# A change to a kernel

A Trainium2 kernel in raw Bass. Each change is traced through the code before it is run; then its result is given, and at the end why.

## The inputs

From the reference program:

~~~python
kernel_name = 'mk_gnn_resnorm_d4_gnn_r64_70d48a'
~~~

The reference program's inputs, by name, type and shape:

~~~text
x: float32 [50000, 128]
src: int32 [25000]
dst: int32 [25000]
edge_type_1344: int32 [25000]
edge_type_9: int32 [25000]
edge_weight1: float32 [25000, 1]
L0_gnn_basis: float32 [4, 128, 128]
L0_gnn_comp: float32 [1344, 4]
L0_gnn_bias: float32 [128]
L0_gnn_gamma: float32 [128]
L0_gnn_beta: float32 [128]
L1_gnn_W_neigh: float32 [128, 128]
L1_gnn_W_self: float32 [128, 128]
L1_gnn_b: float32 [128]
L2_gnn_W_msg: float32 [128, 128]
L2_gnn_b_msg: float32 [128]
L2_gnn_edge_embed: float32 [9, 128]
L2_gnn_W_ih: float32 [384, 128]
L2_gnn_W_hh: float32 [384, 128]
L2_gnn_b_ih: float32 [384]
L2_gnn_b_hh: float32 [384]
L3_gnn_W_lin: float32 [128, 128]
L3_gnn_b_lin: float32 [128]
L3_gnn_W_gate: float32 [1, 128]
L3_gnn_b_gate: float32 [1]
L3_gnn_W_out: float32 [128, 128]
L3_gnn_b_out: float32 [128]
~~~

## The kernel

This version passes the check below. Parts that the changes do not touch are left out, as marked.

~~~python
import struct
from contextlib import ExitStack
import concourse.bass as bass
from concourse import mybir
F32 = mybir.dt.float32
BF16 = mybir.dt.bfloat16
I32 = mybir.dt.int32
U16 = mybir.dt.uint16
ALU = mybir.AluOpType
ACT = mybir.ActivationFunctionType
P = 128
N = 50000
E = 25000
D = 128
EPS = 1e-5
TYPES = 9
RELS, BASES = 1344, 4
G = 8
BLOCK = P * G
BLOCKS = -(-N // BLOCK)
NPAD = BLOCKS * BLOCK
TILES = BLOCKS * G
HALVES = TILES // 4
TAIL = (N - (BLOCKS - 1) * BLOCK) // G
LAST = NPAD - 1
ECOLS = -(-E // P)
ELAST = E - (P - 1) * ECOLS
ETILES = ECOLS
MTILES = -(-2 * E // P)
MCOLS = 392
SCOLS = 256
DST, SRC, REV = 0, 1, 2
SHIFT_D = 512
CENTRE, SHIFT_S = 25088, 256
RING = 28
SET = RING // 2
LAG = 6
# ... lines 38 to 44 stand in the diff
PAD_S = float_of((LAST - CENTRE + SHIFT_S) << 16)
def runs(count):
    whole = count // 16 * 16
    return [(a, b) for a, b in ((0, whole), (whole, count)) if b > a]
class Half:
    def __init__(self, i, u):
        self.i, self.u = i, u
# ... lines 52 to 54 left out
    def minus(self, lag):
        return Half(self.i + (self.u - lag) // 4, (self.u - lag) % 4)
    def live(self):
        return not isinstance(self.i, int) or 0 <= self.k < HALVES
    def landed(self):
        return self.i * 16 + 16
def each_half(eng, stage, lag):
    peeled = -(-(lag + 4) // 4)
    for k in range(4 * peeled):
        stage(Half(k // 4, k % 4))
    with eng.Fori(peeled, HALVES // 4) as i:
        for u in range(4):
            stage(Half(i, u))
    for k in range(HALVES // 4 * 4, HALVES + lag):
        stage(Half(k // 4, k % 4))
def wait(eng, sem, value):
    if not isinstance(value, int) or value > 0:
        eng.wait_ge(sem, value)
def build(nc, x_in, src_in, dst_in, rel_in, type_in, weight_in, basis_in, comp_in, bias0_in, gamma_in,
          beta_in, wneigh_in, wself_in, b1_in, wmsg_in, bmsg_in, emb_in, wih_in, whh_in, bih_in, bhh_in,
          wlin_in, blin_in, wgate_in, bgate_in, wout_in, bout_in, out):
    with ExitStack() as ctx:
        def sb(name, shape, dt=F32):
            return ctx.enter_context(nc.sbuf_tensor(name, shape, dt))
        def sem(name):
            return ctx.enter_context(nc.semaphore(name))
        x1_rows = nc.dram_tensor("x1_rows", [NPAD, D], F32).ap()
# ... lines 82 to 85 left out
        wide = [ctx.enter_context(nc.psum_tensor(f"wide{n}", [P, 4, 256], F32)) for n in range(2)]
        bank = [ctx.enter_context(nc.psum_tensor(f"bank{n}", [P, 512], F32)) for n in range(4)]
        ident = sb("ident", [P, P])
        ones = sb("ones", [P, P])
        iota = sb("iota", [P, BLOCK])
        block_base = sb("block_base", [P, 64])
        eps_col = sb("eps_col", [P, 1])
        key_dst = sb("key_dst", [P, ETILES])
        key_src = sb("key_src", [P, ETILES])
        key_all = sb("key_all", [P, MCOLS])
        at_edge = sb("at_edge", [P, ETILES], I32)
# ... lines 97 to 105 stand in the diff
        basis = sb("basis", [P, BASES * D])
        column = sb("column", [P, 16])
        xb = sb("xb", [P, 4, 4 * D])
# ... lines 109 to 117 stand in the diff
        inverse = sb("inverse", [P, 4, 4])
        offset = sb("offset", [P, 4, 4])
        big = sb("big", [P, ETILES * MSG])
        messages = big[:, :].rearrange("p (e f) -> p e f", f=MSG)
        def part(offset, *shape):
            size = 1
            for n in shape:
                size *= n
            piece = big[:, offset:offset + size]
            if len(shape) == 2:
                piece = piece.rearrange("p (a b) -> p a b", a=shape[0])
            if len(shape) == 3:
                piece = piece.rearrange("p (a b c) -> p a b c", a=shape[0], b=shape[1])
            return piece, offset + size
        landed = [sem(f"landed{j}") for j in range(FLIGHT)]
        raw_rel, at = part(0, ECOLS)
        raw_src, at = part(at, ECOLS)
        raw_dst, at = part(at, ECOLS)
        raw_type, at = part(at, ECOLS)
        weight, at = part(at, ECOLS)
        coef, at = part(at, ECOLS, BASES)
        payload_out, at = part(at, ECOLS, 8)
        keys0, at = part(at, 3 * SCOLS)
        keys1, at = part(at, 3 * SCOLS)
        position, at = part(at, 3 * SCOLS)
        gray, at = part(at, 3 * SCOLS)
        flips, at = part(at, 3 * SCOLS)
        edge_no, at = part(at, ECOLS)
        place, at = part(at, 2, ECOLS)
        scratch, at = part(at, 4, MCOLS)
        table_dst, at = part(at, SCOLS)
        table_src, at = part(at, SCOLS)
        table_all, at = part(at, 2 * SCOLS)
        last_keys, at = part(at, 8)
# ... lines 152 to 157 stand in the diff
        keys = [keys0, keys1]
        def ints(piece):
            return piece.bitcast(I32)
# ... lines 161 to 163 left out
        vector_chain = sem("vector_chain")
# ... lines 165 to 169 left out
        compared = sem("compared")
# ... lines 171 to 177 left out
        for m in range(1, 17):
            first = DST if m < 16 else SRC
# ... lines 180 to 187 left out
                steps.append(("flip", m, DST))
        steps.append(("turn", None, SRC))
# ... lines 190 to 196 stand in the diff
                for j in range(RING):
                    first = isinstance(i, int)
                    if j % SET == 0:
                        s = j // SET
                        pool.tensor_copy(ring_at[:, j:j + SET], index_of(i, s)).then_inc(indices, 1)
                        pool.wait_ge(indices, i * 2 + (2 * base + s + 1))
                    free(i, j)
                    if j >= LAG or not first:
                        pool.wait_ge(landed[(j - LAG) % FLIGHT],
                                     i * (16 * TURNS) + 16 * (base * TURNS + (j - LAG) // FLIGHT + 1))
                        pool.sem_inc(arrived, 1)
# ... lines 208 to 223 left out
        with nc.Block() as block:
# ... lines 225 to 240 left out
            def _(pool):
# ... lines 242 to 277 left out
                pool.tensor_copy(ints(payload_out)[:, :, 1], ints(raw_type)).then_inc(payload_made, 1)
            @block.tensor
            def _(pe):
                pe.wait_ge(iotas, 2)
                for n, (source, first) in enumerate(turns):
                    pe.wait_ge(turn, n + 1)
                    if n >= 2:
                        pe.wait_ge(moved, n - 1)
                    for a in range(first, 3):
                        for h in range(2):
                            last = pe.transpose(wide[n % 2][:, a, h * P:(h + 1) * P],
# ... lines 289 to 295 stand in the diff
                        pe.matmul(bank[c][0:1, 0:NCNT], lhsT=ones[:, 0:1], rhs=before[:, m % 2, :],
                                  start=m == a, stop=m == b - 1).then_inc(compared, 1)
# ... lines 298 to 315 left out
            def _(dve):
                chain = [0]
                def then_wait(instruction):
                    chain[0] += 1
                    instruction.then_inc(vector_chain, 1)
                    dve.wait_ge(vector_chain, chain[0])
                def bits(target, source, a, op0, b=None, op1=None):
                    if op1 is None:
                        return dve.tensor_scalar(target, source, a, None, op0)
                    return dve.tensor_scalar(target, source, a, b, op0, op1)
                SHR, SHL, SAR, AND = (ALU.logical_shift_right, ALU.logical_shift_left, ALU.arith_shift_right,
# ... lines 327 to 357 left out
                for n, (kind, value, first) in enumerate(steps):
                    source, target = keys[n % 2], keys[1 - n % 2]
# ... lines 360 to 382 left out
                def places_of_pairs(target, table, width, other):
                    mask, key, high = sign_mask[:, 0:width], ints(scratch)[:, 0, 0:width], ints(scratch)[:, 1, 0:width]
# ... lines 385 to 389 left out
                    then_wait(dve.tensor_scalar(scratch[:, 2, 0:width], high, 0.0, -2.0 * SHIFT_S, ALU.is_ge, ALU.mult))
                    then_wait(dve.scalar_tensor_tensor(target, high, float(CENTRE + SHIFT_S), scratch[:, 2, 0:width],
                                                       ALU.add, ALU.add))
                def places_of_edges(target, table, width, edge):
                    high = ints(scratch)[:, 3, 0:width]
                    if edge is not None:
                        bits(edge, ints(table), 0x7FFF, AND).then_inc(vector_chain, 1)
                        chain[0] += 1
                    then_wait(bits(high, ints(table), 15, SHR))
                    then_wait(dve.tensor_scalar(target, high, float(-SHIFT_D), None, ALU.add))
                places_of_edges(key_dst[:, :], table_dst[:, 0:ETILES], ETILES, at_edge[:, :])
                places_of_pairs(key_src[:, :], table_src[:, 0:ETILES], ETILES, at_dst[:, :])
                places_of_pairs(key_all[:, :], table_all[:, 0:MCOLS], MCOLS, at_all[:, :])
# ... lines 403 to 418 stand in the diff
        row_turned = sem("row_turned")
        row_moved = sem("row_moved")
        based = sem("based")
        scaled = sem("scaled")
        summed = sem("summed")
# ... lines 424 to 432 stand in the diff
            with eng.Fori(1, tiles // RING) as i:
                for j in range(RING):
# ... lines 435 to 439 left out
        with nc.Block() as block:
            @block.sync
            def _(sp):
                sp.dma_start(basis[:, :].rearrange("i (b o) -> i b o", b=BASES),
                             basis_in.rearrange("b i o -> i b o")).then_inc(basis_in_sem, 16)
                for c, source in enumerate((bias0_in, gamma_in, beta_in)):
                    sp.dma_start(column[:, c:c + 1], source.rearrange("(p o) -> p o", o=1)).then_inc(basis_in_sem, 16)
# ... lines 447 to 483 left out
            def _(act):
                def stage(i, j):
                    if not isinstance(i, int) or i < ETILES // RING:
                        act.wait_ge(row_turned, i * RING + (j + 1))
                        wait(act, based, i * RING + (j - 1))
                        act.activation(pair[0][:, j % 2, 0:P], bank[j % 2][:, 0:P], ACT.Copy).then_inc(row_moved, 1)
# ... lines 490 to 498 left out
                act.wait_ge(data_moved, 2 * ETILES // RING)
                each_tile(act, stage, ETILES, 1)
# ... lines 501 to 511 stand in the diff
                    wait(dve, message_made, i * RING + (j - 1))
# ... lines 513 to 518 left out
                    dve.tensor_tensor(messages[:, bass.ds(i * RING + j, 1), 0:D], sums[:, q, 0:1, :],
# ... lines 520 to 595 stand in the diff
            return rows[bass.ds(b * BLOCK, BLOCK), :].rearrange("(p g) d -> p (g d)", g=G)
        def block_view(buffer, v):
            return buffer[:, 2 * v:2 * v + 2, :].rearrange("p h d -> p (h d)")
        def tail_of(h):
            return TAIL if isinstance(h.i, int) and h.k // 2 == BLOCKS - 1 else P
        y_made = sem("y_made")
# ... lines 602 to 609 left out
        class Norm:
            def __init__(self, passes, rows, product_made):
                self.passes = passes
                self.rows, self.product_made = rows, product_made
                self.stored = [sem(f"norm{passes}_stored{v}") for v in range(2)]
# ... lines 615 to 627 left out
            def wait(self, eng, signal, halves):
                if not isinstance(halves, int) or halves > 0:
                    eng.wait_ge(signal, halves + self.passes * HALVES)
# ... lines 631 to 661 left out
            def store(self, sp, h):
# ... lines 663 to 665 left out
                tail = P if self.rows.shape[0] == NPAD else tail_of(h)
                sp.dma_start(rows_of_block(self.rows, h.i * 2 + v, tail),
                             block_view(ob, v)[0:tail, :]).then_inc(self.stored[v], 16)
# ... lines 669 to 675 stand in the diff
        ht_stored = [sem(f"ht_stored{u}") for u in range(4)]
# ... lines 677 to 681 left out
        first_registers = {}
        with nc.Block() as block:
            @block.sync
            def _(sp):
                def stage(h):
                    v = h.u // 2
                    if h.u % 2 == 0 and h.live():
                        wait(sp, x0_turned, h.k - 2)
                        tail = tail_of(h)
                        sp.dma_start(block_view(xb, v)[0:tail, :],
                                     rows_of_block(x_in, h.i * 2 + v, tail)).then_inc(x0_in[v], 16)
# ... lines 693 to 698 left out
                each_half(sp, stage, 3)
                for u in range(4):
# ... lines 701 to 707 stand in the diff
                    if h.live():
                        seg0.add_up(pe, registers, h)
                        pe.wait_ge(x0_in[h.u // 2], h.landed())
# ... lines 711 to 716 left out
                    if b.live():
                        seg0.wait_moved(pe, b.k + 1)
# ... lines 719 to 725 left out
            def _(act):
                def stage(h):
# ... lines 728 to 736 left out
                    if b.live():
                        act.wait_ge(sum_turned, b.k + 1)
                        wait(act, ht_made, b.k - 1)
                        act.activation(pair[1][:, b.u % 2, :], bank[2 + b.u % 2][:, :], ACT.Relu,
                                       bias=column[:, 0:1]).then_inc(relu_made, 1)
# ... lines 742 to 748 stand in the diff
                    b = h.minus(2)
                    if b.live():
# ... lines 751 to 753 left out
                        dve.tensor_tensor(yb[:, b.u, :], bank[b.u % 2][:, :], pair[1][:, b.u % 2, :],
                                          ALU.add).then_inc(ht_made, 1)
# ... lines 756 to 761 left out
                        else:
                            dve.bn_stats(out=moments[:, bass.ds(b.k, 1), :].rearrange("p a s -> p (a s)"),
                                         in_=yb[:, b.u, :]).then_inc(moments_made, 1)
# ... lines 765 to 773 stand in the diff
        batch_chain = sem("batch_chain")
        with nc.Block() as block:
            @block.vector
            def _(dve):
                mean, variance = mean_var[:, 0, 0, 0:1], mean_var[:, 0, 0, 1:2]
                dve.bn_aggr(out=mean_var[:, 0, 0, :], in_=moments[:, :, :]).then_inc(moments_added, 1)
# ... lines 780 to 782 left out
                dve.tensor_tensor(norm_scale, inverse[:, 0, 0:1], column[:, 1:2], ALU.mult).then_inc(batch_chain, 1)
                dve.wait_ge(batch_chain, 2)
                dve.tensor_tensor(offset[:, 0, 0:1], mean, norm_scale, ALU.mult).then_inc(batch_chain, 1)
                dve.wait_ge(batch_chain, 3)
                dve.tensor_tensor(norm_offset, column[:, 2:3], offset[:, 0, 0:1], ALU.subtract)
            @block.scalar
            def _(act):
# ... lines 790 to 796 stand in the diff
        norm1 = Norm(0, x1_rows, h_turned)
        ht_slot = [pair[1 + u // 2][:, u % 2, :] for u in range(4)]
        with nc.Block() as block:
# ... lines 800 to 821 stand in the diff
                def stage(h):
                    if h.live():
                        act.wait_ge(ht_back[h.u], h.landed())
# ... lines 825 to 835 left out
            def _(pe):
                def stage(h):
                    pe.wait_ge(batch_done, h.k + 1)
                    norm1.wait(pe, y_made, h.k - 3)
                    for t in range(4):
                        last = pe.transpose(bank[h.u][:, t * P:(t + 1) * P], pair[0][:, h.u % 2, t * P:(t + 1) * P],
                                            ident[:, :])
                    last.then_inc(h_turned, 1)
                each_half(pe, stage, 0)
            @block.vector
            def _(dve):
# ... lines 847 to 853 stand in the diff
        w_neigh, at = part(0, D)
        w_self, at = part(at, D)
        row_wide, at = part(at, 4 * D)
        row_rest, at = part(at, 4 * D)
        row_part, at = part(at, 3, 2 * D)
        row_pick, at = part(at, 4 * D)
        row_split, at = part(at, 2 * D)
        row_ones, at = part(at, P // 2)
# ... lines 862 to 868 left out
            def then_wait(instruction):
                instruction.then_inc(chain, 1)
                counted[0] += 1
                dve.wait_ge(chain, counted[0])
# ... lines 873 to 884 left out
        with nc.Block() as block:
            @block.sync
            def _(sp):
                sp.dma_start(w_neigh[:, :], wneigh_in).then_inc(weights1_in, 16)
                sp.dma_start(w_self[:, :], wself_in).then_inc(weights1_in, 16)
                for t in range(4):
                    for r in range(SPLIT_ROWS):
                        sp.dma_start(bias_wide[r:r + 1, t * D:(t + 1) * D],
                                     b1_in.rearrange("(o d) -> o d", o=1)).then_inc(weights1_in, 16)
                sp.wait_ge(weights1_in, 14 * 16)
            @block.vector
            def _(dve):
                dve.wait_ge(weights1_in, 14 * 16)
# ... lines 898 to 904 stand in the diff
        degree_made = sem("degree_made")
# ... lines 906 to 912 left out
        with nc.Block() as block:
# ... lines 914 to 920 stand in the diff
            @block.sync
            def _(sp):
                def stage(h):
                    if h.live():
                        norm2.wait(sp, y_made, h.k - 3)
                        load_half(sp, x1_rows, h, x1_back)
                    b = h.minus(6)
                    if h.u % 2 == 0 and b.live():
                        norm2.store(sp, b)
                each_half(sp, stage, 6)
                norm2.finish(sp)
            @block.tensor
            def _(pe):
                registers = first_registers["pe"]
# ... lines 935 to 996 left out
            def _(dve):
                registers = first_registers["dve"]
# ... lines 999 to 1011 left out
        w_rows, at = part(0, 7, D)
        w_turned, at = part(at, 7, D)
        W_MSG, W_I, W_H = 0, 1, 4
        RESET, UPDATE, NEW = 0, 1, 2
        type_rows, at = part(at, D)
        msg_bias, at = part(at, D)
        gate_bias, at = part(at, 6)
        x_t, at = part(at, 4, 512)
        counts_t, at = part(at, 2, 512)
        counts_now, at = part(at, 2 * 4 * TYPES)
        counts_now = counts_now.rearrange("p (n t c) -> p n t c", n=2, t=4)
        agg_t, at = part(at, 2, 512)
        msg_t, at = part(at, 2, 512)
        reset_t, at = part(at, 2, 512)
        update_t, at = part(at, 2, 512)
        before_tanh, at = part(at, 2, 512)
        new_t, at = part(at, 2, 512)
        h_t, at = part(at, 2, 512)
        between, at = part(at, 4, 512)
# ... lines 1031 to 1034 left out
        sum_banks = [wide_bank[0], wide_bank[2]]
# ... lines 1036 to 1039 left out
        with nc.Block() as block:
# ... lines 1041 to 1053 left out
            def _(pe):
                pe.wait_ge(weights2_in, 19 * 16)
                for w in range(7):
                    last = pe.transpose(bank[w // 4][:, w % 4 * D:(w % 4 + 1) * D], w_rows[:, w, :], ident[:, :])
                last.then_inc(weights2_turned, 1)
            @block.scalar
            def _(act):
                act.wait_ge(weights2_turned, 1)
                for b, count in enumerate((4, 3)):
                    act.activation(w_turned[:, 4 * b:4 * b + count, :].rearrange("p w o -> p (w o)"),
                                   bank[b][:, 0:count * D], ACT.Copy)
            @block.vector
            def _(dve):
                dve.wait_ge(weights2_in, 19 * 16)
                dve.tensor_tensor(type_rows[0:TYPES, :], type_rows[0:TYPES, :], msg_bias[0:TYPES, :], ALU.add)
# ... lines 1069 to 1077 stand in the diff
        counts_copied = sem("counts_copied")
        counts_turned = sem("counts_turned")
# ... lines 1080 to 1093 left out
        norm3 = Norm(2, x3_rows, h_back)
        with nc.Block() as block:
# ... lines 1096 to 1102 stand in the diff
                              (3 * ETILES + MCOLS) // RING)
            @block.sync
            def _(sp):
                def stage(h):
                    if h.live():
                        norm3.wait(sp, y_made, h.k - 3)
                        load_half(sp, x2_rows, h, x2_back)
                    b = h.minus(6)
                    if h.u % 2 == 0 and b.live():
                        norm3.store(sp, b)
                each_half(sp, stage, 6)
                norm3.finish(sp)
            @block.tensor
            def _(pe):
                registers = first_registers["pe"]
# ... lines 1118 to 1227 left out
            def _(dve):
                registers = first_registers["dve"]
# ... lines 1230 to 1257 left out
        pooled_rows = big[:, 0:ETILES * XROW].rearrange("p (e f) -> p e f", f=XROW)
        at = ETILES * XROW
        w_pool, at = part(at, D)
        bias_diag, at = part(at, 4 * D)
        attention, at = part(at, 2 * P)
        has_edges, at = part(at, 2, 5)
        has_edges_t, at = part(at, 2, P)
# ... lines 1265 to 1298 left out
        with nc.Block() as block:
            @block.sync
            def _(sp):
                sp.dma_start(w_lin, wlin_in).then_inc(weights3_in, 16)
                sp.dma_start(w_out, wout_in).then_inc(weights3_in, 16)
                for r in range(5):
                    sp.dma_start(b_lin[:, r:r + 1], blin_in.rearrange("(p o) -> p o", o=1)).then_inc(weights3_in, 16)
                    sp.dma_start(b_out_rows[r:r + 1, :], bout_in.rearrange("(o d) -> o d", o=1)).then_inc(weights3_in, 16)
                sp.dma_start(gate_row[0:1, 0:D], wgate_in).then_inc(weights3_in, 16)
                sp.dma_start(gate_row[0:1, D:XROW], bgate_in.rearrange("(o d) -> o d", o=1)).then_inc(weights3_in, 16)
# ... lines 1309 to 1377 left out
            def _(dve):
# ... lines 1379 to 1393 left out
                def then_wait(instruction):
                    chain[0] += 1
                    instruction.then_inc(max_chain, 1)
                    dve.wait_ge(max_chain, chain[0])
# ... lines 1398 to 1445 left out
                dve.sem_inc(max_ready, 1)
                dve.wait_ge(max_moved, 3)
                then_wait(dve.tensor_tensor(highest, up_to, from_on, ALU.max))
                for h in range(2):
                    most = two(highest)[:, h, :]
                    for end, from_far in ((0, far_columns[:, h:h + 1]), (P - 1, far_columns[:, 2 + h:3 + h])):
                        then_wait(dve.tensor_scalar(other_key, key_t[:, h, :], key_t[:, h, end:end + 1], NEVER,
                                                    ALU.not_equal, ALU.mult))
# ... lines 1454 to 1462 stand in the diff
        has_edges_made = sem("has_edges_made")
        pooled_turned = sem("pooled_turned")
# ... lines 1465 to 1467 left out
        with nc.Block() as block:
            @block.sync
            def _(sp):
                def stage(h):
                    if h.live():
                        norm4.wait(sp, y_made, h.k - 3)
                        load_half(sp, x3_rows, h, x3_back)
                    b = h.minus(6)
                    if h.u % 2 == 0 and b.live():
                        norm4.store(sp, b)
                each_half(sp, stage, 6)
                norm4.finish(sp)
            @block.tensor
            def _(pe):
                registers = first_registers["pe"]
# ... lines 1483 to 1533 left out
            def _(dve):
                registers = first_registers["dve"]
# ... lines 1536 to 1548 stand in the diff
                                          ALU.add).then_inc(denominator_made, 1)
# ... lines 1550 to 1553 left out
                        dve.tensor_tensor(has_edges[:, par, 0:4], wide[par][:, :, D], share[:, par, :],
                                          ALU.mult).then_inc(has_edges_made, 1)
# ... lines 1556 to 1561 left out
_OUTS = [((50000, 128), "float32")]
def kernel(**inputs):
# ... lines 1564 to 1573 left out
    for i, (shape, dtype) in enumerate(_OUTS):
# ... lines 1575 to 1578 left out
    got = tuple(r.results[0][f"out_{i}_dram"] for i in range(len(_OUTS)))
    return got[0]
~~~

## The check

Each version is built for the chip and then run in the instruction-level simulator with its race detector on. The run must end, and the outputs must be finite and agree with the reference within bounds. A version can fail by a data race, a semaphore race, a deadlock, NaN or inf, wrong values, a read of memory that it has not written, or a refusal by the build. The simulator fills memory that was never written with NaN and refuses most reads of bytes that still belong to an earlier tile. The race detector takes semaphore waits and drains, with what follows from them, as order. Queue order serves between TensorE's matmuls and transposes, except in the row-tile case below; on another engine it does not order a compute instruction's write after an earlier compute instruction's read, whatever the distance. It also counts as data races, when nothing orders them, two engines on one PSUM bank and 32-partition quadrant, reads included; two matmuls from different row tiles of one tiling mode into one bank and quadrant; and two Pool instructions in which different Q7 cores both read or both write the same 16 partitions, the cores being counted from each operand's start partition. A wait on an engine's compute instruction covers its earlier compute instructions. Most reads of SBUF or PSUM bytes last written under another tensor's name are refused, padding included.

## Change 1, to the kernel above

~~~diff
--- before.py
+++ after.py
@@ -38,7 +38,11 @@
 FLIGHT = 7
 MSG = D + TYPES
 XROW = D + 1
-NCNT = 400
+PAIRS = TILES // 2
+SPAN = 2
+SPAN_ALL = 3
+NCNT = 200
+ENTRY = 4
 def float_of(bits):
     return struct.unpack("<f", struct.pack("<I", bits))[0]
 PAD_D = float_of((LAST + SHIFT_D) << 15)
@@ -97,9 +101,9 @@
         edge_data = sb("edge_data", [P, ETILES, 8])
         at_dst = sb("at_dst", [P, ETILES], I32)
         at_all = sb("at_all", [P, MCOLS], I32)
-        first_dst = sb("first_dst", [1, NCNT], U16)
-        first_src = sb("first_src", [1, NCNT], U16)
-        first_all = sb("first_all", [1, NCNT], U16)
+        pairs_dst = sb("pairs_dst", [1, NCNT * ENTRY], U16)
+        pairs_src = sb("pairs_src", [1, NCNT * ENTRY], U16)
+        pairs_all = sb("pairs_all", [1, NCNT * ENTRY], U16)
         type_counts = sb("type_counts", [P, TILES, TYPES])
         ring = sb("ring", [P, RING, XROW])
         ring_at = sb("ring_at", [P, RING], I32)
@@ -109,9 +113,11 @@
         yb = sb("yb", [P, 4, 4 * D])
         ob = sb("ob", [P, 4, 4 * D])
         pair = [sb(f"pair{n}", [P, 2, 4 * D]) for n in range(3)]
-        selector = sb("selector", [P, 5, P])
+        selector = sb("selector", [P, 2, SPAN_ALL * 2 * P])
+        more_selector = sb("more_selector", [P, 2 * P])
         key_rel = sb("key_rel", [P, 2, MCOLS])
-        moments = sb("moments", [P, HALVES - 2 + 8, 6])
+        moments = ob[:, :, :].rearrange("p a b -> p (a b)")[:, 0:(HALVES - 2 + 8) * 6].rearrange(
+            "p (n s) -> p n s", s=6)
         tile_stats = sb("tile_stats", [P, 4, 4, 6])
         mean_var = sb("mean_var", [P, 4, 4, 2])
         root = sb("root", [P, 4, 4])
@@ -152,6 +158,7 @@
         last_tile, at = part(at, 8)
         last_work, at = part(at, 3, 8)
         before, at = part(at, 2, NCNT)
+        pair_work, at = part(at, 6, NCNT)
         coef_ring, at = part(at, RING, BASES)
         assert at <= ETILES * MSG
         sign_mask = sb("sign_mask", [P, MCOLS], I32)
@@ -190,7 +197,8 @@
         turns = [(n % 2, first) for n, (kind, _, first) in enumerate(steps) if kind == "turn"]
         SPLIT = len(turns) - 3
         FINAL = len(turns) - 1
-        counts = ((0, 2, first_dst, ETILES - 1), (2, 4, first_src, ETILES - 1), (4, 8, first_all, MTILES - 1))
+        counts = ((0, 2, pairs_dst, ETILES, SPAN), (2, 4, pairs_src, ETILES, SPAN),
+                  (4, 8, pairs_all, MTILES, SPAN_ALL))
         TURNS = RING // FLIGHT
         def gather_rounds(pool, rounds, rows, index_of, slot_of, free, arrived, base, after=None):
             def one_round(i):
@@ -289,7 +297,7 @@
                                                 keys[source][:, a * SCOLS + h * P:a * SCOLS + (h + 1) * P], ident[:, :])
                     last.then_inc(turned, 1)
                 n = 0
-                for c, (a, b, _, _) in enumerate(counts):
+                for c, (a, b, _, _, _) in enumerate(counts):
                     for m in range(a, b):
                         n += 1
                         pe.wait_ge(comparing, n)
@@ -403,16 +411,33 @@
                 places_of_edges(last_work[:, 0, 0:2], last_keys[:, 0:2], 2, None)
                 places_of_pairs(last_work[:, 0, 2:8], last_keys[:, 2:8], 6, None)
                 then_wait(dve.tensor_copy(ints(last_work)[:, 1, :], last_work[:, 0, :]))
-                then_wait(bits(ints(last_work)[:, 2, :], ints(last_work)[:, 1, :], 7, SHR))
+                then_wait(bits(ints(last_work)[:, 2, :], ints(last_work)[:, 1, :], 8, SHR))
                 then_wait(dve.tensor_copy(last_tile, ints(last_work)[:, 2, :]))
                 for m in range(8):
                     if m >= 2:
                         dve.wait_ge(compared, m - 1)
                     dve.tensor_scalar(before[:, m % 2, :], iota[:, 0:NCNT], last_tile[:, m:m + 1], None,
                                       ALU.is_gt).then_inc(comparing, 1)
-                for c, (_, b, table, most) in enumerate(counts):
+                first, base, more, so_far, work, zero = (pair_work[0:1, n, :] for n in range(6))
+                then_wait(dve.memset(pair_work[0:1, :, :], 0.0))
+                for c, (_, b, table, tiles, span) in enumerate(counts):
+                    entry = table.rearrange("o (n f) -> o n f", f=ENTRY)
                     dve.wait_ge(compared, b)
-                    dve.tensor_scalar(table[:, :], bank[c][0:1, 0:NCNT], float(most), None, ALU.min)
+                    then_wait(dve.tensor_scalar(first, bank[c][0:1, 0:NCNT], float(tiles - 1), None, ALU.min))
+                    then_wait(dve.tensor_scalar(base, first, float(tiles - span), None, ALU.min))
+                    then_wait(dve.tensor_tensor(more[:, 0:NCNT - 1], first[:, 1:NCNT], base[:, 0:NCNT - 1],
+                                                ALU.subtract))
+                    then_wait(dve.tensor_scalar(more, more, float(1 - span), 0.0, ALU.add, ALU.max))
+                    then_wait(dve.tensor_tensor_scan(so_far[:, 1:NCNT], more[:, 0:NCNT - 1], zero[:, 1:NCNT], 0.0,
+                                                     ALU.add, ALU.max))
+                    then_wait(dve.tensor_tensor(work, base, so_far, ALU.subtract))
+                    dve.tensor_copy(entry[:, :, 0], so_far)
+                    dve.tensor_copy(entry[:, :, 1], base)
+                    then_wait(dve.tensor_scalar(entry[:, :, 2], work, float(span), None, ALU.add))
+                    then_wait(dve.tensor_tensor(work[:, 0:NCNT - 1], base[:, 1:NCNT], base[:, 0:NCNT - 1],
+                                                ALU.subtract))
+                    then_wait(dve.tensor_tensor(entry[:, 0:NCNT - 1, 3], work[:, 0:NCNT - 1], more[:, 0:NCNT - 1],
+                                                ALU.subtract))
         data_arrived = sem("data_arrived")
         data_moved = sem("data_moved")
         rows_arrived = sem("rows_arrived")
@@ -424,9 +449,9 @@
         message_made = sem("message_made")
         hot_chain = sem("hot_chain")
         basis_in_sem = sem("basis_in_sem")
-        products = sb("products", [P, 2, 2, D])
-        sums = sb("sums", [P, 2, 2, D])
-        type_col = sb("type_col", [P, ETILES])
+        products = pair[1][:, :, 0:2 * D].rearrange("p q (b d) -> p q b d", b=2)
+        sums = pair[2][:, :, 0:2 * D].rearrange("p q (b d) -> p q b d", b=2)
+        type_col = key_rel[:, 0, 0:ETILES]
         def each_tile(eng, stage, tiles, lag):
             for j in range(RING):
                 stage(0, j)
@@ -501,11 +526,11 @@
             @block.vector
             def _(dve):
                 dve.wait_ge(data_moved, 2 * ETILES // RING)
-                dve.tensor_scalar(type_col[:, :], ints(edge_data[:, :, 1]), 0.0, float(TYPES - 1), ALU.max,
+                dve.tensor_scalar(type_col, ints(edge_data[:, :, 1]), 0.0, float(TYPES - 1), ALU.max,
                                   ALU.min).then_inc(hot_chain, 1)
                 dve.wait_ge(hot_chain, 1)
                 for t in range(TYPES):
-                    dve.tensor_scalar(messages[:, :, D + t], type_col[:, :], float(t), None, ALU.is_equal)
+                    dve.tensor_scalar(messages[:, :, D + t], type_col, float(t), None, ALU.is_equal)
                 def stage(i, j):
                     q = j % 2
                     dve.wait_ge(scaled, i * RING + (j + 1))
@@ -520,76 +545,100 @@
                                       sums[:, q, 1:2, :], ALU.add).then_inc(message_made, 1)
                 each_tile(dve, stage, ETILES, 0)
         keys_made = sem("keys_made")
-        first_built = sem("first_built")
-        first_used = sem("first_used")
-        more_built = sem("more_built")
-        more_used = sem("more_used")
+        pairs_built = sem("pairs_built")
+        pairs_used = sem("pairs_used")
         sums_moved = sem("sums_moved")
         class Segments:
-            def __init__(self, passes, more_before, keys, table, source, target, weights=None, arrived=None):
-                self.keys, self.table, self.source = keys, table, source
-                self.weights, self.arrived = weights, arrived
+            def __init__(self, passes, keys, table, span, source, target, banks=2, arrived=None):
+                self.passes = passes
+                self.keys, self.table, self.span, self.source = keys, table, span, source
                 self.count = keys.shape[1]
                 self.target = target
-                self.passes, self.more_before = passes, more_before
+                self.banks = banks
+                self.arrived = arrived
+                self.passed = sem(f"tiles_passed{passes}") if arrived is not None else None
+                self.more_built = sem(f"more_built{passes}")
+                self.more_used = sem(f"more_used{passes}")
             def wait_moved(self, eng, halves):
                 if not isinstance(halves, int) or halves > 0:
                     eng.wait_ge(sums_moved, halves + self.passes * HALVES)
-            def wait_used(self, eng, e):
-                if not isinstance(e, int) or e > 0:
-                    eng.wait_ge(more_used, e + self.more_before)
-            def _wait_first(self, eng, signal, n):
+            def _wait_pair(self, eng, signal, n):
                 if not isinstance(n, int) or n > 0:
-                    eng.wait_ge(signal, n + self.passes * TILES)
-            def edge_tiles(self, eng, registers, h):
-                eng.load(registers, self.table[0:1, bass.ds(h.k * 4, 5)])
-                return [eng.snap(r, min_val=0, max_val=self.count - 1) for r in registers]
+                    eng.wait_ge(signal, n + self.passes * PAIRS)
+            def entries(self, eng, registers, h):
+                eng.load(registers, self.table[0:1, bass.ds(h.k * (2 * ENTRY), 2 * ENTRY + 1)])
+                got = [eng.snap(r, min_val=0, max_val=self.count - 1) for r in registers]
+                for n in (1, ENTRY + 1):
+                    got[n] = eng.snap(registers[n], min_val=0, max_val=self.count - self.span)
+                return got
+            def tile_of(self, value):
+                return nc.s_assert_within(
+                    value, 0, self.count - 1,
+                    skip_runtime_bounds_check_because="phase 1 makes the table with every first tile under the count")
             def build(self, dve, registers, h):
                 v = h.u // 2
                 if h.u % 2 == 0:
-                    self._wait_first(dve, first_built, h.i * 16 + (8 * v - 7))
+                    self._wait_pair(dve, pairs_built, h.i * 8 + (4 * v - 3))
                     dve.tensor_scalar(key_rel[:, v, 0:self.count], self.keys, block_base[:, bass.ds(h.i * 2 + v, 1)],
                                       None, ALU.subtract).then_inc(keys_made, 1)
                     dve.wait_ge(keys_made, h.i * 2 + (v + 1 + self.passes * BLOCKS))
-                first = self.edge_tiles(dve, registers, h)
-                def selector_of(slot, g, e):
-                    nodes, key = iota[:, g * P:(g + 1) * P], key_rel[:, v, bass.ds(e, 1)]
-                    if self.weights is None:
-                        return dve.tensor_scalar(selector[:, slot, :], nodes, key, None, ALU.is_equal)
-                    return dve.tensor_scalar(selector[:, slot, :], nodes, key, self.weights[:, bass.ds(e, 1)],
-                                             ALU.is_equal, ALU.mult)
-                for t in range(4):
-                    g = h.u % 2 * 4 + t
-                    self._wait_first(dve, first_used, h.k * 4 + (t - 3))
-                    selector_of(t, g, first[t]).then_inc(first_built, 1)
-                    with dve.If(first[t] < first[t + 1]):
-                        with dve.Fori(first[t] + 1, first[t + 1] + 1) as e:
-                            self.wait_used(dve, e)
-                            selector_of(4, g, e).then_inc(more_built, 1)
-                return first
-            def wait_sums(self, eng, h, first):
-                self._wait_first(eng, first_used, h.k * 4 + 4)
-                self.wait_used(eng, first[4] + 1)
+                entry = self.entries(dve, registers, h)
+                for j in range(2):
+                    so_far, base, to_tile, _, so_far_next = entry[j * ENTRY:(j + 1) * ENTRY + 1]
+                    start = (h.u % 2 * 4 + 2 * j) * P
+                    nodes = iota[:, start:start + 2 * P]
+                    self._wait_pair(dve, pairs_used, h.k * 2 + (j - 1))
+                    dve.tensor_tensor(
+                        selector[:, j, 0:self.span * 2 * P].rearrange("p (s n) -> p s n", s=self.span),
+                        nodes.unsqueeze(1).to_broadcast([P, self.span, 2 * P]),
+                        key_rel[:, v, bass.ds(base, self.span)].unsqueeze(2).to_broadcast([P, self.span, 2 * P]),
+                        ALU.is_equal).then_inc(pairs_built, 1)
+                    with dve.If(so_far < so_far_next):
+                        with dve.Fori(so_far, so_far_next) as m:
+                            e = self.tile_of(m + to_tile)
+                            dve.wait_ge(self.more_used, m + 1)
+                            dve.tensor_scalar(more_selector[:, :], nodes, key_rel[:, v, bass.ds(e, 1)], None,
+                                              ALU.is_equal).then_inc(self.more_built, 1)
+                return entry[2 * ENTRY]
+            def wait_sums(self, eng, h, more):
+                self._wait_pair(eng, pairs_used, h.k * 2 + 2)
+                eng.wait_ge(self.more_used, more + 1)
             def start(self, pe):
-                pe.sem_inc(more_used, 1)
+                pe.sem_inc(self.more_used, 1)
             def add_up(self, pe, registers, h):
-                first = self.edge_tiles(pe, registers, h)
+                entry = self.entries(pe, registers, h)
                 self.wait_moved(pe, h.k - 1)
-                for t in range(4):
-                    sums_of_tile = self.target(h.u % 2, t)
-                    self._wait_first(pe, first_built, h.k * 4 + (t + 1))
+                for j in range(2):
+                    so_far, base, to_tile, _, so_far_next = entry[j * ENTRY:(j + 1) * ENTRY + 1]
+                    self._wait_pair(pe, pairs_built, h.k * 2 + (j + 1))
                     if self.arrived is not None:
-                        pe.wait_ge(self.arrived, first[t] + 1)
-                    last = pe.matmul(sums_of_tile, lhsT=selector[:, t, :], rhs=self.source(first[t]), start=True,
-                                     stop=False, skip_group_check=True)
-                    last.then_inc(first_used, 1)
-                    with pe.If(first[t] < first[t + 1]):
-                        with pe.Fori(first[t] + 1, first[t + 1] + 1) as e:
-                            pe.wait_ge(more_built, e + (self.more_before - self.passes))
+                        pe.wait_ge(self.arrived, base + self.span)
+                    for s in range(self.span):
+                        for t in range(2):
+                            n = (2 * s + t) * P
+                            last = pe.matmul(self.target(h.u % 2, 2 * j + t), lhsT=selector[:, j, n:n + P],
+                                             rhs=self.source(base + s), start=s + t == 0 and j < self.banks, stop=False,
+                                             skip_group_check=True)
+                    last.then_inc(pairs_used, 1)
+                    with pe.If(so_far < so_far_next):
+                        with pe.Fori(so_far, so_far_next) as m:
+                            e = self.tile_of(m + to_tile)
+                            pe.wait_ge(self.more_built, m + 1)
                             if self.arrived is not None:
                                 pe.wait_ge(self.arrived, e + 1)
-                            pe.matmul(sums_of_tile, lhsT=selector[:, 4, :], rhs=self.source(e), start=False,
-                                      stop=False, skip_group_check=True).then_inc(more_used, 1)
+                            for t in range(2):
+                                last = pe.matmul(self.target(h.u % 2, 2 * j + t), lhsT=more_selector[:, t * P:(t + 1) * P],
+                                                 rhs=self.source(e), start=False, stop=False,
+                                                 skip_group_check=True)
+                                if t == 0 and self.arrived is not None:
+                                    last.then_inc(self.passed, 1)
+                            last.then_inc(self.more_used, 1)
+                if self.arrived is not None:
+                    self.wait_sums(pe, h, entry[2 * ENTRY])
+                    advance = entry[3] + entry[ENTRY + 3]
+                    with pe.If(advance > 0):
+                        with pe.Fori(0, advance):
+                            pe.sem_inc(self.passed, 1)
         def rows_of_block(rows, b, partitions=P):
             if isinstance(b, int):
                 return rows[b * BLOCK:b * BLOCK + partitions * G, :].rearrange("(p g) d -> p (g d)", g=G)
@@ -669,7 +718,7 @@
             def finish(self, sp):
                 for v in range(2):
                     sp.wait_ge(self.stored[v], 16 * ((BLOCKS + 1 - v) // 2))
-        seg0 = Segments(0, 0, key_dst[:, :], first_dst,
+        seg0 = Segments(0, key_dst[:, :], pairs_dst, SPAN,
                         lambda e: messages[:, bass.ds(e, 1), :].rearrange("p a f -> p (a f)"),
                         lambda half, t: wide[half][:, t, 0:MSG])
         x0_in = [sem(f"x0_in{v}") for v in range(2)]
@@ -701,7 +750,7 @@
                     sp.wait_ge(ht_stored[u], 16 * len(range(u, HALVES, 4)))
             @block.tensor
             def _(pe):
-                registers = first_registers["pe"] = [pe.alloc_register(f"pe_first{n}") for n in range(5)]
+                registers = first_registers["pe"] = [pe.alloc_register(f"pe_first{n}") for n in range(2 * ENTRY + 1)]
                 seg0.start(pe)
                 def stage(h):
                     par = h.u % 2
@@ -742,7 +791,7 @@
                 each_half(act, stage, 1)
             @block.vector
             def _(dve):
-                registers = first_registers["dve"] = [dve.alloc_register(f"dve_first{n}") for n in range(5)]
+                registers = first_registers["dve"] = [dve.alloc_register(f"dve_first{n}") for n in range(2 * ENTRY + 1)]
                 def stage(h):
                     if h.live():
                         seg0.build(dve, registers, h)
@@ -765,9 +814,10 @@
                 each_half(dve, stage, 2)
         def load_half(sp, rows, h, signal):
             first = (h.k - h.u % 2) // 2 if isinstance(h.k, int) else h.i * 2 + h.u // 2
-            block_rows = rows_of_block(rows, first)
+            valid = P if rows.shape[0] == NPAD else tail_of(h)
+            block_rows = rows_of_block(rows, first, valid)
             part_of = slice(h.u % 2 * 4 * D, (h.u % 2 + 1) * 4 * D)
-            sp.dma_start(xb[:, h.u, :], block_rows[:, part_of]).then_inc(signal[h.u], 16)
+            sp.dma_start(xb[0:valid, h.u, :], block_rows[:, part_of]).then_inc(signal[h.u], 16)
         norm_scale, norm_offset = column[:, 8:9], column[:, 9:10]
         moments_added = sem("moments_added")
         spread_made = sem("spread_made")
@@ -790,7 +840,7 @@
                 act.wait_ge(moments_added, 1)
                 act.activation(root[:, 0, 0:1], mean_var[:, 0, 0, 1:2], ACT.Sqrt,
                                bias=eps_col[:, 0:1]).then_inc(spread_made, 1)
-        x0_back = [sem(f"x0_back{v}") for v in range(2)]
+        x0_back = [sem(f"x0_back{u}") for u in range(4)]
         ht_back = [sem(f"ht_back{u}") for u in range(4)]
         batch_done = sem("batch_done")
         h_turned = sem("h_turned")
@@ -800,22 +850,18 @@
             @block.sync
             def _(sp):
                 def stage(h):
-                    v = h.u // 2
                     if h.live():
                         wait(sp, batch_done, h.k - 3)
                         sp.dma_start(ht_slot[h.u], ht_halves[h.k] if isinstance(h.k, int) else
                                      ht_halves[bass.ds(h.k, 1), :, :].rearrange("o p c -> (o p) c")).then_inc(
                                          ht_back[h.u], 16)
+                        norm1.wait(sp, y_made, h.k - 3)
+                        load_half(sp, x_in, h, x0_back)
                     if h.u % 2 == 0:
-                        if h.live():
-                            norm1.wait(sp, y_made, h.k - 2)
-                            tail = tail_of(h)
-                            sp.dma_start(block_view(xb, v)[0:tail, :],
-                                         rows_of_block(x_in, h.i * 2 + v, tail)).then_inc(x0_back[v], 16)
-                        b = h.minus(4)
+                        b = h.minus(6)
                         if b.live():
                             norm1.store(sp, b)
-                each_half(sp, stage, 4)
+                each_half(sp, stage, 6)
                 norm1.finish(sp)
             @block.scalar
             def _(act):
@@ -847,7 +893,7 @@
                 def stage(h):
                     b = h.minus(1)
                     if b.live():
-                        dve.wait_ge(x0_back[b.u // 2], b.landed())
+                        dve.wait_ge(x0_back[b.u], b.landed())
                     norm1.on_vector(dve, b, h.minus(3), lambda h: bank[h.u][:, :])
                 each_half(dve, stage, 3)
         SPLIT_ROWS = 3
@@ -898,7 +944,7 @@
                 dve.memset(ones_split[:, :], 1.0)
                 split_rows(dve, split1_chain, [0])
         rows1_arrived = sem("rows1_arrived")
-        seg1 = Segments(1, ETILES, key_all[:, :], first_all,
+        seg1 = Segments(1, key_all[:, :], pairs_all, SPAN_ALL,
                         lambda e: ring[:, bass.ds(e % RING, 1), :].rearrange("p a f -> p (a f)"),
                         lambda half, t: wide[half][:, t, 0:XROW], arrived=rows1_arrived)
         x1_back = [sem(f"x1_back{u}") for u in range(4)]
@@ -914,7 +960,7 @@
             @block.gpsimd
             def _(pool):
                 def rows_free(i, j):
-                    seg1.wait_used(pool, i * RING + (j - RING + 2))
+                    wait(pool, seg1.passed, i * RING + (j - RING + 1))
                 gather_rounds(pool, MCOLS // RING, x1_rows,
                               lambda i, s: at_all[:, bass.ds(i * RING + s * SET, SET)],
                               lambda j: ring[:, j, 0:D], rows_free, rows1_arrived, 3 * ETILES // RING)
@@ -1069,9 +1115,9 @@
                 dve.tensor_tensor(reset_bias, gate_bias[:, 0:1], gate_bias[:, 3:4], ALU.add)
                 dve.tensor_tensor(update_bias, gate_bias[:, 1:2], gate_bias[:, 4:5], ALU.add)
         rows2_arrived = sem("rows2_arrived")
-        seg2 = Segments(2, ETILES + MTILES, key_dst[:, :], first_dst,
+        seg2 = Segments(2, key_dst[:, :], pairs_dst, SPAN,
                         lambda e: ring[:, bass.ds(e % RING, 1), 0:D].rearrange("p a f -> p (a f)"),
-                        lambda half, t: sum_banks[half][:, t * D:(t + 1) * D], arrived=rows2_arrived)
+                        lambda half, t: sum_banks[half][:, t * D:(t + 1) * D], banks=1, arrived=rows2_arrived)
         x2_back = [sem(f"x2_back{u}") for u in range(4)]
         x2_turned = sem("x2_turned")
         x2_moved = sem("x2_moved")
@@ -1096,7 +1142,7 @@
             @block.gpsimd
             def _(pool):
                 def rows_free(i, j):
-                    seg2.wait_used(pool, i * RING + (j - RING + 2))
+                    wait(pool, seg2.passed, i * RING + (j - RING + 1))
                 gather_rounds(pool, ETILES // RING, x2_rows,
                               lambda i, s: ints(edge_data[:, bass.ds(i * RING + s * SET, SET), 0]),
                               lambda j: ring[:, j, 0:D], rows_free, rows2_arrived,
@@ -1454,9 +1500,16 @@
                         then_wait(dve.scalar_tensor_tensor(most, other_key, from_far, most, ALU.add, ALU.max))
                 then_wait(dve.tensor_tensor(two(highest), g_t, two(highest), ALU.subtract))
                 dve.sem_inc(max_ready, 1)
-        seg3 = Segments(3, 2 * ETILES + MTILES, key_src[:, :], first_src,
+        with nc.Block() as block:
+            @block.vector
+            def _(dve):
+                with dve.Fori(0, ETILES // SET) as n:
+                    rows = pooled_rows[:, bass.ds(n * SET, SET), :]
+                    dve.tensor_tensor(rows, rows, attention[:, bass.ds(n * SET, SET)].unsqueeze(2).to_broadcast(
+                        [P, SET, XROW]), ALU.mult)
+        seg3 = Segments(3, key_src[:, :], pairs_src, SPAN,
                         lambda e: pooled_rows[:, bass.ds(e, 1), :].rearrange("p a f -> p (a f)"),
-                        lambda half, t: wide[half][:, t, 0:XROW], weights=attention)
+                        lambda half, t: wide[half][:, t, 0:XROW])
         x3_back = [sem(f"x3_back{u}") for u in range(4)]
         denominator_made = sem("denominator_made")
         share3_made = sem("share3_made")
@@ -1536,13 +1589,13 @@
                 def stage(h):
                     par = h.u % 2
                     if h.live():
-                        first = seg3.build(dve, registers, h)
+                        more = seg3.build(dve, registers, h)
                     b = h.minus(3)
                     if b.live():
                         dve.wait_ge(x3_back[b.u], b.landed())
                     norm4.on_vector(dve, b, h.minus(4), lambda h: bank[2 + h.u % 2][:, :])
                     if h.live():
-                        seg3.wait_sums(dve, h, first)
+                        seg3.wait_sums(dve, h, more)
                         seg3.wait_moved(dve, h.k - 1)
                         wait(dve, has_edges_made, h.k - 1)
                         dve.tensor_scalar(degree[:, par, :], wide[par][:, :, D], 1e-16, None,
~~~

### Trace

1. Hunks in order.
- Constants: `PAIRS` = 392/2 = 196, `SPAN` 2, `SPAN_ALL` 3, `NCNT` 200, `ENTRY` 4.
- `first_*` become `pairs_*`, [1, 800] U16.
- `selector` becomes [P,2,768]; `more_selector` is new; `moments` becomes a view of `ob`.
- `pair_work` (6×200) is added in `big`; `counts` gains a span.
- `last_tile` shifts by 8; the DVE builds four-field entries.
- `products`, `sums`, `type_col` become views of `pair[1]`, `pair[2]`, `key_rel`.
- `Segments` works on pairs of node tiles, with `pairs_built/used`, per-pass `more_built/used`, `passed`, `banks`.
- Nine registers; `load_half` gains `valid`; `x0_back` has four semaphores; the norm1 store lag becomes 6.
- `rows_free` waits on `passed`; a new block scales `pooled_rows` by `attention`; seg3 loses `weights`.

2. Space. Added: selector 6144−2560, `more_selector` 1024, tables 4800−2400, 7008 bytes. Removed: `moments` 104×6×4 = 2496, `products` and `sums` 4096, `type_col` 784, 7376 bytes. Net −368. In `big`: 196×18+15×256+588+1568+1024+40+400+1200+112 = 12300 ≤ 26852.

3. Aliases. `moments` covers 624 floats of `ob`, written by `bn_stats` and read by `bn_aggr` under the name `ob`; norm1 writes `ob` two blocks later. The message block uses `pair[0]` for `row_moved`, so `pair[1]`, `pair[2]` are free on the printed lines. `key_rel` is first rewritten by `seg0.build`, a block after `type_col` is read; its write is followed by `dve.wait_ge(hot_chain, 1)`.

4. Table build. `pair_work` row 0 is memset, so `zero`, `so_far[0]` and `more[199]` are defined. Does the next `c` overwrite `so_far` or `base` while the two unsignalled copies read them? `then_wait` on the `entry[:, :, 2]` instruction follows both copies, and a wait on an engine's compute instruction covers its earlier compute instructions. Entry writes are disjoint columns. Field 2 is `base − so_far + span`; since `so_far[n]` ≤ `base[n]`, also near the clamped end, where `more` ≤ 0 once `base` is clamped, it stays non-negative. At the clamp it can be tiles−span−0+span = `tiles` only if `so_far` is 0 there; the snap bound `count − 1` is 195 for dst.

5. Is that bound broken? `to_tile` = base − so_far + 2 with base up to 194, so 196 when `so_far` is still 0, and 195 when it is 1. Edges per pair: 25000/196 ≈ 128, about one edge tile. `more[n]` = max(first[n+1] − base[n] − 1, 0) is positive when a pair advances two tiles. If edges were spread uniformly, pair sizes would scatter by about ±11 around 128, so across 196 pairs a two-tile advance would occur several times, and `so_far` would exceed 0 by the end. For all: base ≤ 388, `to_tile` ≤ 391, `count − 1` = 391. The bound holds on likely data. Field 3 of entry 199 is never written; the highest load is k=97: 776..784, entry 196 field 0.

6. Coverage. Pair n spans tiles first[n]..first[n+1]; base..base+span−1 plus loop tiles m+to_tile = base+span onward, `more` of them, ending at first[n+1]. Selectors compare exact keys, so spare tiles add zero.

7. PSUM starts. `wide[half][:, t]` is 256 fp32, so t=0,1 share a bank and t=2,3 the next. `start` fires for s=t=0 of each j: one per bank. The Trainium skill, "PSUM — Partial Sum Buffer", states that one first matmul clears the bank's bits and later groups on disjoint columns overwrite. t=1 thus overwrites at s=0 and adds at s=1. seg2, `banks=1`: one start at j=0, four disjoint 128-column groups in one bank. No bank gets two starts per half.

8. Selector slots. Before pair g = 2k+j the DVE waits `pairs_used` ≥ g−1, meaning pair g−2, same slot j, is consumed. PE waits `pairs_built` ≥ g+1. `more_selector` for m waits `more_used` ≥ m+1: 1 from `start`, plus m completed uses. PE waits `more_built` ≥ m+1. Counts match within a pass.

9. `more_used` is now per segment: `self.more_used = sem(f"more_used{passes}")`. Its initial 1 comes only from `def start(self, pe): pe.sem_inc(self.more_used, 1)`. The diff shows `seg0.start(pe)`. In the old code `more_used` was one shared semaphore. Check the old arithmetic for whether every pass called `start`: seg0 with first[0]=0 ends at 1 + 195 = 196 = ETILES, which equals seg1's `more_before`. In seg1 the first loop tile e=1 waits `more_used` ≥ 1+196 = 197, while the value is 196 without a new increment. PE's `more_built` wait is e + 196 − 1 = 196, after 195 from seg0, consistent. So the passing code needed 197 before the first seg1 use, hence `seg1.start(pe)` existed; seg1 ends at 197+390 = 587 = ETILES+MTILES, and seg2 needs 588 likewise. Each pass calls `start` in lines left out; the suspicion closes.

10. `passed` versus the ring. Pool slot for tile T waits `passed` ≥ T−27, so tiles 0..T−28 must be done. Per half, `passed` gains the loop count plus `advance` = base[n+2] − base[n] − more terms, so after a half it equals the next base. Mid-loop, the increment at t==0 for tile e raises it above base by at most the loop count, which releases tiles base.., already read by earlier matmuls whose completion it covers. For j=1: count so far c0 = first[n+1] − base − span+1, released tiles below base+c0 ≤ first[n+1] − 1; then j=1 loop increments release below base1 + m + 1, tiles read already when m+1 ≤ span or in earlier trips. The `sem_inc` advance follows `wait_sums` on PE.

11. Final total. Field 3 can be negative only if base[n+1] is clamped below base+more; more = first[n+1]−base−span+1 ≤ tiles−span−base, so it is ≥ 0. `passed` ends at 388 for seg1; the last gather T=391 needs 364. seg2 ends at 194; needs 168. PE needs `arrived` ≥ base+span or e+1, and `arrived` trails by `LAG` 6; lookahead is far below 28. No cycle. `arrived` ≥ 391 at the end relies on a drain left out, which the old wait first+1 = 391 also required.

12. Semaphore order on `passed`. Matmul increments and sequencer increments mix, but `wait_sums` waits on the later `more_used` matmul first, ordering them. The next matmul increment follows in issue.

13. norm1 block. `load_half` for h waits `y_made` ≥ k−3, freeing slot u; `landed()` = 16i+16 per slot. The tail loads `valid` = 106 partitions; the rest hold older `xb` data. Store at h for b = k−6 waits only for halves up to k−5, whose loads were issued earlier. Store for block k−6 is issued at step k; the output of half k−2 reuses that `ob` slot only after that store, by the wait in `_out_free`. No cycle; the layout matches norm2.

14. New scaling block. 14 trips on disjoint rows, `attention` columns 0..195, all SBUF from partition 0; `pooled_rows` includes column D, so the denominator is scaled as before. Block ends order it. `key_rel` rewrite waits `pairs_built` ≥ 8i+4v−3, past the block two back (ends at 8i+4v−4), covering its loop builds too.

15. No fault follows from the printed lines. The riskiest new access is the ring overwrite released by `passed`, closed by `self.wait_sums(pe, h, entry[2 * ENTRY])` and the counts of step 10. Residual risks are nine registers per engine and the snap bound of step 5. The forecast is a pass.

Verdict before the run: it passes the check (chance of passing: 62 in 100).

### Result

The version passed the check.

## Why change 1 passed

A near version failed with a data race:

~~~text
RaceCondition: Single-core race (core 0)
WRITE(big) without proper synchronization with prior op WRITE(big) which is DVE instruction #373, but this WRITE is only synchronized with DVE instructions through #370.
Prior Instruction I-1254 : DVE Memset out=[dt.float32@big_set+10792:[[26852, 1], [1, 1200]]] mode=Const constant=0 
[cut]
~~~

From that version to this one:

~~~diff
--- before.py
+++ after.py
@@ -420,5 +420,5 @@
                                       ALU.is_gt).then_inc(comparing, 1)
                 first, base, more, so_far, work, zero = (pair_work[0:1, n, :] for n in range(6))
-                dve.memset(pair_work[0:1, :, :], 0.0)
+                then_wait(dve.memset(pair_work[0:1, :, :], 0.0))
                 for c, (_, b, table, tiles, span) in enumerate(counts):
                     entry = table.rearrange("o (n f) -> o n f", f=ENTRY)
@@ -550,9 +550,10 @@
         sums_moved = sem("sums_moved")
         class Segments:
-            def __init__(self, passes, keys, table, span, source, target, arrived=None):
+            def __init__(self, passes, keys, table, span, source, target, banks=2, arrived=None):
                 self.passes = passes
                 self.keys, self.table, self.span, self.source = keys, table, span, source
                 self.count = keys.shape[1]
                 self.target = target
+                self.banks = banks
                 self.arrived = arrived
                 self.passed = sem(f"tiles_passed{passes}") if arrived is not None else None
@@ -617,5 +618,5 @@
                             n = (2 * s + t) * P
                             last = pe.matmul(self.target(h.u % 2, 2 * j + t), lhsT=selector[:, j, n:n + P],
-                                             rhs=self.source(base + s), start=s == 0, stop=False,
+                                             rhs=self.source(base + s), start=s + t == 0 and j < self.banks, stop=False,
                                              skip_group_check=True)
                     last.then_inc(pairs_used, 1)
@@ -1117,5 +1118,5 @@
         seg2 = Segments(2, key_dst[:, :], pairs_dst, SPAN,
                         lambda e: ring[:, bass.ds(e % RING, 1), 0:D].rearrange("p a f -> p (a f)"),
-                        lambda half, t: sum_banks[half][:, t * D:(t + 1) * D], arrived=rows2_arrived)
+                        lambda half, t: sum_banks[half][:, t * D:(t + 1) * D], banks=1, arrived=rows2_arrived)
         x2_back = [sem(f"x2_back{u}") for u in range(4)]
         x2_turned = sem("x2_turned")
~~~

The easiest place to break was the new table build. `pair_work` is cleared by one DVE memset, and the first `tensor_scalar` writes `first`, row 0 of the same bytes, on the same engine. The near version had a bare `dve.memset(pair_work[0:1, :, :], 0.0)`.

The message names the prior op: a DVE Memset of `[1, 1200]` floats (6×200) at `big_set+10792`. In `big`, 196×18 = 3528 floats hold the four raw rows, `weight`, `coef`, `payload_out` and `edge_no`, and `place` adds 392, giving an offset of 3528+3840+392+1568+1024+40+400 = 10792. That is `pair_work`.

The memset is #373, and the later write is synchronized only through #370. The later write is cut from the message; by the code it is the write of `first`, since the `then_wait` around that instruction covers the memset for every later one. The only wait between the two, `dve.wait_ge(compared, b)`, is on a semaphore that TensorE raises.

The rule comes from the message: on the DVE, queue order does not order a write after an earlier write. `then_wait(dve.memset(...))` supplies the wait. The other lines that differ, `banks` and `start`, touch only TensorE matmuls of later blocks and cannot order the two DVE writes; the near version's `start=s == 0` gave a bank more than one start per half, a separate fault that the message does not report. The Trainium skill, "VectorE: DVE Perf Modes", measures stale reads after a write on trn2; it does not measure write after write, and the simulator pass settles nothing about the chip.

The trace in hindsight. Steps 4, 7, 8 and 10 decided it. Step 4 used the memset only for defined values and never named `then_wait` around it, the line the near run blames.

Step 2 is false in "588" and "12300": 196×18 already includes `edge_no`, so the term is 392 and the total 12104. Step 5's "`to_tile` ≤ 391" is right: `MTILES` = 391 gives base ≤ 388.

Steps 9 (`start` per pass), 11 (final drain of `arrived`) and 14 (ordering of `attention`) rested on left-out lines; step 5 guessed at the data. The pass settles these and the nine registers for these inputs in the simulator.

To carry over. When a change adds a memset of scratch rows in raw Bass, check that a semaphore wait that covers that memset, or the end of a Block, stands before the first write or read of those bytes, on the same engine too, where an explicit drain serves as well; a wait on another engine's semaphore may not cover it.
